# A change to a kernel

A Trainium2 kernel in raw Bass. Each change is traced through the code before it is run; then its result is given, and at the end why.

## The inputs

From the reference program:

~~~python
kernel_name = 'mk_lm_tower_d1_tok_ids1024_r4_f4419e'
~~~

The reference program's inputs, by name, type and shape:

~~~text
x: int32 [64, 128]
L0_tok_emb: float32 [8000, 256]
L0_tok_Wq: float32 [256, 256]
L0_tok_bq: float32 [256]
L0_tok_Wk: float32 [256, 256]
L0_tok_bk: float32 [256]
L0_tok_Wv: float32 [256, 256]
L0_tok_bv: float32 [256]
L0_tok_Wo: float32 [256, 256]
L0_tok_bo: float32 [256]
L0_attn_B_w: float32 [64, 256]
L0_attn_C_w: float32 [256, 64]
L0_attn_gate_w: float32 [256, 256]
L0_attn_gate_b: float32 [256]
L0_attn_log_decay: float32 [256]
L0_ffn_weight: float32 [256, 256]
~~~

## The kernel

This version passes the check below. Parts that the changes do not touch are left out, as marked.

~~~python
from contextlib import ExitStack
import concourse.bass as bass
from concourse import mybir
fp32 = mybir.dt.float32
f32r = mybir.dt.float32r
i32 = mybir.dt.int32
ALU = mybir.AluOpType
ACT = mybir.ActivationFunctionType
AX = mybir.AxisListType
BATCH, SEQ = 64, 128
VOCAB, D = 8000, 256
HEADS = 16
HD = D // HEADS
STATE = 64
P = 128
C = D // P
PAIRS = BATCH // 2
STEPS = 8
HPS = 4
HP = HEADS // 2
VW = 32
HALF = HEADS // 2
VROW = HD + HALF * VW
SUMMED = (3, 4, 5)
AHEAD = 3
EPS = 1e-5
SCALE = HD ** -0.5
def build(nc, x, emb, wqT, bq, wkT, bk, wvT, bv, woT, bo, b_w, c_wT, gate_wT, gate_b, log_decay, ffn_wT, out):
    ctx = ExitStack()
    with ctx:
        def sb(name, shape, dt=fp32):
            return ctx.enter_context(nc.sbuf_tensor(name, shape, dt))
        def bank(name):
            return ctx.enter_context(nc.psum_tensor(name, [P, 512], fp32))
        def sem(name):
            return ctx.enter_context(nc.semaphore(name))
# ... lines 37 to 39 left out
        wk, wq, wv, wg, wo, ws = ([sb(f"{n}{part}", [P, C, D], f32r) for part in "hl"]
                                  for n in ("wk", "wq", "wv", "wg", "wo", "ws"))
        wf_sign = sb("wf_sign", [P, C, D], f32r)
# ... lines 43 to 47 left out
        powers_tok = sb("powers_tok", [P, D])
        earlier_raw, earlier = sb("earlier_raw", [P, SEQ]), sb("earlier", [P, SEQ], f32r)
        ones_col = sb("ones_col", [P, 2])
        gb_row = sb("gb_row", [P, D])
        zero_col, unit_col, eps_col = sb("zero_col", [P, 1]), sb("unit_col", [P, C]), sb("eps_col", [P, 2])
        bv_rows, bo_row = sb("bv_rows", [P, 2, D]), sb("bo_row", [P, D])
# ... lines 54 to 58 left out
        xT, h1T = ([sb(f"{n}{part}", [P, C, 2, SEQ], f32r) for part in "hl"]
                                for n in ("xT", "h1T"))
        ctxT = [[sb(f"ctxT{part}{p}", [P, C, 2, SEQ], f32r) for part in "hl"] for p in range(2)]
# ... lines 62 to 69 left out
        inv_sum, inv_wide = sb("inv_sum", [P, 2, HALF, 2]), sb("inv_wide", [P, 2 * HEADS, HD])
        inv_rows, ctx_feat = sb("inv_rows", [P, C * 2 * SEQ]), sb("ctx_feat", [P, C, 2, SEQ])
        h0 = [sb(f"h0{p}", [P, 2, D]) for p in range(2)]
        h1 = sb("h1", [P, 2, D])
        stats1, stats2 = sb("stats1", [P, 2, 6]), sb("stats2", [P, 2, 6])
        mv1, mv2 = sb("mv1", [P, 2, 2]), sb("mv2", [P, 2, 2])
        ve1, ve2 = sb("ve1", [P, 2]), sb("ve2", [P, 2])
        rs1, rs2 = sb("rs1", [P, 2]), sb("rs2", [P, 2])
        mean_scaled, y_rest = sb("mean_scaled", [P, 2]), sb("y_rest", [P, 2, D])
        ones_rows, sign_row = earlier_raw, sb("sign_row", [P, D])
        gate_in, gate_tanh = sb("gate_in", [P, 2, D]), sb("gate_tanh", [P, 2, D])
        state_mid, state_in = sb("state_mid", [P, 2, D]), sb("state_in", [P, 2, D])
        gate_row, state_row = sb("gate_row", [P, D]), sb("state_row", [P, D])
        gate_bias = sb("gate_bias", [P, 2, D])
        row_mean = sb("row_mean", [P, C + 1])
        state_high, state_low = (sb(f"state_{n}", [P, 2, D], f32r) for n in ("high", "low"))
        gated = sb("gated", [P, 2, D])
# ... lines 87 to 91 left out
        g0, g1, g2, g3 = (bank(f"ps_g{i}") for i in range(4))
# ... lines 93 to 104 left out
        earlier_made, dve_gate, eps_made = sem("earlier_made"), sem("dve_gate"), sem("eps_made")
        col_copied, rs1_done, rs2_done = sem("col_copied"), sem("rs1_done"), sem("rs2_done")
        gathered = [[sem(f"gathered{p}{b}") for b in range(2)] for p in range(2)]
        stored = [sem(f"stored{p}") for p in range(2)]
        pe_x, pe_k, pe_q, pe_v = sem("pe_x"), sem("pe_k"), sem("pe_q"), sem("pe_v")
        pe_scores, pe_pT, pe_pv = sem("pe_scores"), sem("pe_pT"), sem("pe_pv")
        pe_inv, pe_o = sem("pe_inv"), sem("pe_o")
        pe_gate, pe_state, pe_sums, pe_h1T, pe_ffn = (sem("pe_gate"), sem("pe_state"), sem("pe_sums"),
                                                        sem("pe_h1T"), sem("pe_ffn"))
        dve_sum = sem("dve_sum")
        act_x, act_exp, act_pT, act_inv = sem("act_x"), sem("act_exp"), sem("act_pT"), sem("act_inv")
        act_ctxT, act_tanh, act_h1T = sem("act_ctxT"), sem("act_tanh"), sem("act_h1T")
        dve_max, dve_v, dve_inv, dve_ctx = (sem("dve_max"), sem("dve_v"), sem("dve_inv"),
                                                     sem("dve_ctx"))
        dve_h0, dve_st1, dve_mv1, dve_ve1 = (sem("dve_h0"), sem("dve_st1"), sem("dve_mv1"), sem("dve_ve1"))
        pool_h1, dve_st2, dve_mv2, dve_ve2, pool_rest = (sem("pool_h1"), sem("dve_st2"), sem("dve_mv2"), sem("dve_ve2"),
                                                      sem("pool_rest"))
        rest_step, dve_mid, ones_made, signs_summed, sign_copied, dve_scaled, bias_step, pool_bias = sem("rest_step"), sem("dve_mid"), sem("ones_made"), sem("signs_summed"), sem("sign_copied"), sem("dve_scaled"), sem("bias_step"), sem("pool_bias")
        act_khi, act_qhi = sem("act_khi"), sem("act_qhi")
        dve_ctxlo = sem("dve_ctxlo")
        pool_inv = sem("pool_inv")
        dve_klo, dve_qlo, dve_xlo, dve_h1lo = sem("dve_klo"), sem("dve_qlo"), sem("dve_xlo"), sem("dve_h1lo")
        state_highs, state_lows = sem("state_highs"), sem("state_lows")
        dve_in, dve_gated, dve_y = sem("dve_in"), sem("dve_gated"), sem("dve_y")
        block = ctx.enter_context(nc.Block())
        def exists(pair):
            return not isinstance(pair, int) or 0 <= pair < PAIRS
        def await_event(eng, semaphore, per, pair, nth):
            if exists(pair):
                eng.wait_ge(semaphore, pair * per + nth)
        def await_dma(eng, semaphore, pair, par):
            if exists(pair):
                eng.wait_ge(semaphore, pair * 8 + (16 - 8 * par))
        def await_stack(eng, pair, par):
            if exists(pair):
                eng.wait_ge(stacked[par], pair * 72 + (144 - 72 * par))
        def turns(eng, turn, ahead=()):
            for t in range(-2, 6):
                for at, prepare in ahead:
                    if t == at:
                        prepare()
                turn(t, t % 2)
            with eng.Fori(3, PAIRS // 2 - 1) as body:
                turn(body * 2, 0)
                turn(body * 2 + 1, 1)
            for t in range(PAIRS - 2, PAIRS + 4):
                turn(t, t % 2)
        def before(t, s, back):
            return (t, s - back) if s >= back else (t - 1, s - back + STEPS)
        @block.sync
        def _(sp):
            sp.dma_start(x_raw[:], x).then_inc(x_loaded, 16)
            chunked = [w.rearrange("(c p) o -> p c o", p=P)
                       for w in (wkT, wqT, wvT, woT, gate_wT, ffn_wT)]
            for i in range(3):
                sp.dma_start(raw[i][:], chunked[i]).then_inc(raw_loaded[i], 16)
            sp.dma_start(bw_sb[:], b_w).then_inc(w_loaded, 16)
            sp.dma_start(cw_sb[:], c_wT).then_inc(w_loaded, 16)
            for i in range(3):
                sp.wait_ge(w_low, i + 1)
                sp.dma_start(raw[i][:], chunked[3 + i]).then_inc(raw_loaded[i], 16)
            def turn(t, par):
                if exists(t - 4):
                    await_event(sp, dve_y, 1, t - 4, 1)
                    dst = out.rearrange("(n b) p d -> n p b d", b=2)[t - 4]
                    sp.dma_start(dst, y[par][:]).then_inc(stored[par], 16)
                if exists(t + 1):
                    nxt = 1 - par
                    if isinstance(t, int) and t < 1:
                        sp.wait_ge(zeroed, 2 * t + 4)
                    await_event(sp, pe_scores, STEPS, t - 1, STEPS)
                    for half_done, src, rows in ((act_khi, k_high, (0, 1)), (dve_klo, k_low, (2,))):
                        await_event(sp, half_done, C, t + 1, C)
                        for a in range(2):
                            for row in rows:
                                at = slice(64 * a + row, 64 * a + 64, 4)
                                sp.dma_start(k_stack[nxt][at, :, a].bitcast(fp32),
                                             src[64 * a:64 * a + 64].bitcast(fp32)).then_inc(stacked[nxt], 16)
                    for half_done, src, rows in ((act_qhi, q_high, (0, 2)), (dve_qlo, q_low, (1,))):
                        await_event(sp, half_done, C, t + 1, C)
                        for row in rows:
                            sp.dma_start(q_stack[nxt][row:P:4].bitcast(fp32),
                                         src[:].bitcast(fp32)).then_inc(stacked[nxt], 16)
# ... lines 188 to 191 left out
        def _(pool):
# ... lines 193 to 204 left out
            pool.wait_ge(earlier_made, 3)
            nc.gpsimd.memset(ones_rows[:], 1.0).then_inc(ones_made, 1)
            pool.wait_ge(const_step, 3)
            pool.wait_ge(ids_ready, 1)
            def copy_ids(pair, par):
                if not exists(pair):
                    return
                for b in range(2):
                    await_dma(pool, gathered[par][b], pair - 2, par)
                    nc.gpsimd.tensor_copy(id_col[par][b][:],
                                          tok_ids[:, bass.ds(pair * 2 + b, 1)]).then_inc(col_copied, 1)
                await_event(pool, col_copied, 2, pair, 2)
                await_event(pool, pe_x, 1, pair - 2, 1)
            def gather(pair, par):
                if not exists(pair):
                    return
                for b in range(2):
                    nc.gpsimd.indirect_dma_start(
                        x_emb[par][b][:], None, emb,
                        bass.IndirectOffsetOnAxis(ap=id_col[par][b][:], axis=0)).then_inc(gathered[par][b], 16)
            def scale(pair, ve, rs, rs_done):
                nc.gpsimd.tensor_tensor(rs[:], ve[:], neg_half[:], ALU.pow).then_inc(rs_done, 1)
            def turn(t, par):
                if exists(t - 2):
                    await_event(pool, dve_ve1, 1, t - 2, 1)
                    await_event(pool, dve_in, 1, t - 3, 1)
                    await_event(pool, dve_gate, 1, t - 3, 1)
                    scale(t - 2, ve1, rs1, rs1_done)
                copy_ids(t + 2, par)
                if exists(t - 3):
                    await_event(pool, dve_gated, 1, t - 3, 1)
                    await_event(pool, pool_rest, 1, t - 4, 1)
                    await_event(pool, pe_h1T, 1, t - 4, 1)
                    nc.gpsimd.tensor_tensor(h1[:], gated[:], h0[1 - par][:], ALU.add).then_inc(pool_h1, 1)
                if exists(t - 1):
                    await_event(pool, dve_inv, 1, t - 1, 1)
                    await_event(pool, pe_inv, 1, t - 2, 1)
                    nc.gpsimd.tensor_tensor(
                        inv_wide[:], inv_sum[:].rearrange("p b i a -> p (b i a)").unsqueeze(2).to_broadcast([P, 2 * HEADS, HD]),
                        ones_col[:, 0:1].unsqueeze(1).to_broadcast([P, 2 * HEADS, HD]), ALU.mult).then_inc(pool_inv, 1)
                if exists(t - 2):
                    await_event(pool, rs1_done, 1, t - 2, 1)
                    nc.gpsimd.tensor_tensor(gate_bias[:], gate_row[:].unsqueeze(1).to_broadcast([P, 2, D]),
                                            rs1[:].unsqueeze(2).to_broadcast([P, 2, D]), ALU.mult).then_inc(bias_step, 1)
                    await_event(pool, bias_step, 1, t - 2, 1)
                    nc.gpsimd.tensor_tensor(gate_bias[:], gate_bias[:], gb_row[:].unsqueeze(1).to_broadcast([P, 2, D]),
                                            ALU.add).then_inc(pool_bias, 1)
                if exists(t - 3):
                    await_event(pool, dve_ve2, 1, t - 3, 1)
                    await_event(pool, dve_y, 1, t - 4, 1)
                    scale(t - 3, ve2, rs2, rs2_done)
                if exists(t - 2):
                    await_event(pool, dve_in, 1, t - 2, 1)
                    await_event(pool, pe_sums, 1, t - 3, 1)
                    nc.gpsimd.tensor_tensor(state_high[:], state_in[:], ones_col[:].unsqueeze(2).to_broadcast([P, 2, D]),
                                            ALU.mult).then_inc(state_highs, 1)
                    await_event(pool, state_highs, 1, t - 2, 1)
                    nc.gpsimd.tensor_tensor(state_low[:], state_in[:], state_high[:].bitcast(fp32),
                                            ALU.subtract).then_inc(state_lows, 1)
                gather(t + 2, par)
                if exists(t - 3):
                    await_event(pool, dve_scaled, 1, t - 3, 1)
                    nc.gpsimd.tensor_tensor(y_rest[:], sign_row[:].unsqueeze(1).to_broadcast([P, 2, D]),
                                            mean_scaled[:].unsqueeze(2).to_broadcast([P, 2, D]), ALU.mult).then_inc(rest_step, 1)
                    await_event(pool, rest_step, 1, t - 3, 1)
                    nc.gpsimd.tensor_tensor(y_rest[:], h1[:], y_rest[:], ALU.subtract).then_inc(pool_rest, 1)
                if isinstance(t, int) and t < 0:
                    nc.gpsimd.memset(k_stack[par][:].bitcast(fp32), 0.0).then_inc(zeroed, 1)
                    nc.gpsimd.memset(q_stack[par][:].bitcast(fp32), 0.0).then_inc(zeroed, 1)
            turns(pool, turn)
        @block.scalar
        def _(act):
# ... lines 277 to 282 left out
            def high_part(dst, src):
                nc.scalar.copy(dst[:], src[:]).then_inc(w_high, 1)
# ... lines 285 to 295 left out
            def turn_weights():
                nc.scalar.activation(e_ld[:], ld_col[:], ACT.Exp, scale=-1.0).then_inc(exp_ld, 1)
                act.wait_ge(wo_flipped, 1)
                nc.scalar.copy(wo_turned[:].rearrange("p k f -> p (k f)"), ps_c[:]).then_inc(turned_copied, 1)
                high_part(wo[0], raw[0])
            def prepare():
                act.wait_ge(fold_made, 1)
                high_part(wg[0], ps_c)
                act.wait_ge(fold_made, 2)
                high_part(ws[0], g1)
            def turn(t, par):
                def exponentials(s):
                    if exists(t):
                        await_event(act, dve_max, STEPS, t, s + 1)
                        p2, s2 = before(t, s, 2)
                        await_event(act, pe_pT, STEPS, p2, s2 + 1)
                        if s - 2 in SUMMED:
                            await_event(act, dve_sum, len(SUMMED), t, s - 2 - SUMMED[0] + 1)
                        for j in range(HPS):
                            at = s % 4 * HPS + j
                            taken = None if s in SUMMED else row_sum[par][:, s // 4, at:at + 1]
                            last = nc.scalar.activation(probs[s % 2][:, j], ps_s[s % 2][:, j * SEQ:j * SEQ + SEQ],
                                                        ACT.Exp, bias=neg_max[s % 2][:, j:j + 1], accum_out=taken)
                        last.then_inc(act_exp, 1)
                def move_probsT(s):
                    pair, st = before(t, s, 2)
                    if exists(pair):
                        await_event(act, pe_pT, STEPS, pair, st + 1)
                        await_event(act, pe_pv, 1, pair - (2 if st < AHEAD else 1), 1)
                        vp = par if s >= 2 else 1 - par
                        nc.scalar.copy(probsT[st][vp if st < AHEAD else 0][:], ps_t[:]).then_inc(act_pT, 1)
                def move_inverse(pair):
                    if exists(pair):
                        await_event(act, pe_inv, 1, pair, 1)
                        await_event(act, dve_ctx, 1, pair - 1, 1)
                        nc.scalar.copy(inv_rows[:], g2[:]).then_inc(act_inv, 1)
                def move_ctx(pair):
                    if exists(pair):
                        await_event(act, dve_ctx, 1, pair, 1)
                        await_event(act, pe_o, 1, pair - 2, 1)
                        await_event(act, pe_gate, 1, pair - 2, 1)
                        await_event(act, pe_state, 1, pair - 2, 1)
                        nc.scalar.copy(ctxT[1 - par][0][:], ctx_feat[:]).then_inc(act_ctxT, 1)
                def move_block(pair, dst, src, filled, freed, done):
                    if exists(pair):
                        await_event(act, filled, 1, pair, 1)
                        await_event(act, freed, 1, pair - 1, 1)
                        nc.scalar.copy(dst[:], src[:]).then_inc(done, 1)
                move_probsT(0)
                exponentials(0)
                move_block(t + 1, xT[0], g3, pe_x, pe_v, act_x)
                move_probsT(1)
                exponentials(1)
                move_probsT(2)
                exponentials(2)
                move_probsT(3)
                if exists(t + 1):
                    if isinstance(t, int) and t == -1:
                        turn_weights()
                    await_event(act, pe_k, 1, t + 1, 1)
                    await_event(act, dve_klo, C, t, C)
                    await_stack(act, t, par)
                    for c in range(C):
# ... lines 359 to 385 left out
        def _(dve):
# ... lines 387 to 402 left out
            def low_part(part, src, n):
                dve.wait_ge(w_high, n)
                nc.vector.tensor_tensor(part[1][:], src, part[0][:].bitcast(fp32), ALU.subtract).then_inc(w_low, 1)
# ... lines 406 to 413 left out
            dve.wait_ge(small_loaded, 112)
            nc.vector.tensor_reduce(row_mean[:, C:C + 1], bo_row[:], axis=AX.X, op=ALU.add).then_inc(means_made, 1)
            dve.wait_ge(means_made, 2)
            for c in range(C):
                nc.vector.scalar_tensor_tensor(wo_cent[:, c], row_mean[:, c:c + 1].to_broadcast([P, D]), -1.0 / D,
                                               raw[0][:, c], ALU.mult, ALU.add).then_inc(wo_centred, 1)
            nc.vector.scalar_tensor_tensor(bo_cent, row_mean[:, C:C + 1].to_broadcast([P, D]), -1.0 / D, bo_row[:],
                                           ALU.mult, ALU.add).then_inc(wo_centred, 1)
            def turn_weights():
                dve.wait_ge(wo_flipped, 1)
                nc.vector.tensor_copy(bo_turned[:, :, 0:P], ps_t[:, D:2 * D].rearrange("p (k f) -> p k f", k=C)).then_inc(turned_copied, 1)
                dve.wait_ge(exp_ld, 1)
                nc.vector.tensor_tensor(e_ld1[:], e_ld[:], unit_col[:], ALU.add).then_inc(prep_step, 1)
                dve.wait_ge(prep_step, 5)
                nc.vector.reciprocal(decay[:], e_ld1[:]).then_inc(prep_step, 1)
                dve.wait_ge(prep_step, 6)
                for c in range(C):
                    nc.vector.tensor_tensor_scan(powers[:, c, 1:SEQ], decay[:, c:c + 1].to_broadcast([P, SEQ - 1]),
                                                 zero_col[:].to_broadcast([P, SEQ - 1]), powers[:, c, 0:1],
                                                 ALU.mult, ALU.add).then_inc(powers_made, 1)
                low_part(wo, raw[0][:], 4)
                dve.wait_ge(raw_loaded[2], 32)
                dve.wait_ge(w_low, 4)
                nc.vector.tensor_scalar(raw[0][:], raw[2][:], 0.0, None, ALU.is_lt).then_inc(prep_step, 1)
                dve.wait_ge(prep_step, 7)
                nc.vector.scalar_tensor_tensor(wf_sign[:], raw[2][:], 0.0, raw[0][:], ALU.is_gt,
                                               ALU.subtract).then_inc(prep_done, 1)
            def prepare():
                dve.wait_ge(fold_made, 1)
                nc.vector.tensor_copy(gate_row[:], g3[:, 0:D]).then_inc(rows_copied, 1)
                dve.wait_ge(powers_turned, 1)
                nc.vector.tensor_copy(powers_tok[:], ps_t[:, 0:D]).then_inc(powers_made, 1)
                low_part(wg, ps_c[:].rearrange("p (c o) -> p c o", c=C), 5)
                dve.wait_ge(fold_made, 2)
                nc.vector.tensor_copy(state_row[:], g2[:, 0:D]).then_inc(rows_copied, 1)
                low_part(ws, g1[:].rearrange("p (c o) -> p c o", c=C), 6)
                dve.wait_ge(powers_made, 3)
                dve.wait_ge(rows_copied, 2)
            def copy_sign_row():
                dve.wait_ge(signs_summed, 1)
                nc.vector.tensor_copy(sign_row[:], g3[:, 0:D]).then_inc(sign_copied, 1)
            def turn(t, par):
                def maxima(s):
                    if exists(t):
                        await_event(dve, pe_scores, STEPS, t, s + 1)
                        p2, s2 = before(t, s, 2)
                        await_event(dve, act_exp, STEPS, p2, s2 + 1)
                        nc.vector.tensor_reduce(neg_max[s % 2][:], ps_s[s % 2][:].rearrange("p (h k) -> p h k", h=HPS),
                                                axis=AX.X, op=ALU.max, negate=True).then_inc(dve_max, 1)
                def low_features(pair, parts, block, high_done, freed, done):
                    if exists(pair):
                        await_event(dve, high_done, 1, pair, 1)
                        await_event(dve, freed, 1, pair - 1, 1)
                        nc.vector.tensor_tensor(parts[1][:].rearrange("p c b s -> p (c b s)"), block[:],
                                                parts[0][:].rearrange("p c b s -> p (c b s)").bitcast(fp32),
                                                ALU.subtract).then_inc(done, 1)
                def norm_stats(pair, h, done_h, stats, done_st):
                    await_event(dve, done_h, 1, pair, 1)
                    for b in range(2):
                        nc.vector.bn_stats(stats[:, b], h[:, b]).then_inc(done_st, 1)
                def await_stats(pair, done_st, used):
                    await_event(dve, used, 1, pair - 1, 1)
                    await_event(dve, done_st, 2, pair, 2)
                def norm_moments(stats, mv, ve, done_mv, done_ve, pair):
                    for b in range(2):
                        nc.vector.bn_aggr(mv[:, b], stats[:, b]).then_inc(done_mv, 1)
                    await_event(dve, done_mv, 2, pair, 2)
                    nc.vector.tensor_tensor(ve[:], mv[:, :, 1], eps_col[:], ALU.add).then_inc(done_ve, 1)
                def sums(s):
                    if exists(t):
                        await_event(dve, act_exp, STEPS, t, s + 1)
                        nc.vector.tensor_reduce(row_sum[par][:, s // 4, s % 4 * HPS:s % 4 * HPS + HPS], probs[s % 2][:],
                                                axis=AX.X, op=ALU.add).then_inc(dve_sum, 1)
                def invert_sums():
                    if exists(t - 1):
                        await_event(dve, act_exp, STEPS, t - 1, STEPS)
                        await_event(dve, dve_sum, len(SUMMED), t - 1, len(SUMMED))
                        await_event(dve, pool_inv, 1, t - 2, 1)
                        nc.vector.reciprocal(inv_sum[:].rearrange("p b i a -> p b a i"),
                                             row_sum[1 - par][:].rearrange("p b (a i) -> p b a i", a=2)).then_inc(dve_inv, 1)
                def normalise_context():
                    if exists(t - 1):
                        await_event(dve, pe_pv, 1, t - 1, 1)
                        await_event(dve, act_inv, 1, t - 1, 1)
                        await_event(dve, dve_ctxlo, 1, t - 2, 1)
                        nc.vector.tensor_tensor(ctx_feat[:].rearrange("p c b s -> p (c b s)"), ps_c[:], inv_rows[:],
                                                ALU.mult).then_inc(dve_ctx, 1)
                def split_low(low, block, bias, high, high_done, done):
                    await_event(dve, high_done, C, t + 1, C)
                    await_stack(dve, t, par)
                    for c in range(C):
                        nc.vector.scalar_tensor_tensor(low[:, c], block[:, c * 256:c * 256 + 256], bias[:, c:c + 1],
                                                       high[:, c].bitcast(fp32), ALU.add,
                                                       ALU.subtract).then_inc(done, 1)
                if exists(t - 2):
                    await_event(dve, pe_o, 1, t - 2, 1)
                    nc.vector.tensor_tensor(h0[par][:], g2[:].rearrange("p (b d) -> p b d", b=2),
                                            bo_row[:].unsqueeze(1).to_broadcast([P, 2, D]),
                                            ALU.add).then_inc(dve_h0, 1)
                    norm_stats(t - 2, h0[par], dve_h0, stats1, dve_st1)
                if exists(t - 2):
                    await_stats(t - 2, dve_st1, rs1_done)
                maxima(0)
                if exists(t - 2):
                    norm_moments(stats1, mv1, ve1, dve_mv1, dve_ve1, t - 2)
                if exists(t - 3):
                    await_event(dve, pe_sums, 1, t - 3, 1)
                    await_event(dve, act_tanh, 1, t - 3, 1)
                    nc.vector.scalar_tensor_tensor(gated[:], gate_tanh[:], 1.0,
                                                   g0[:].rearrange("p (b d) -> p b d", b=2), ALU.add,
                                                   ALU.mult).then_inc(dve_gated, 1)
                if exists(t):
                    await_event(dve, pe_v, 1, t, 1)
                    await_event(dve, pe_pv, 1, t - 2, 1)
                    nc.vector.tensor_tensor(
                        v_wide[par][:, :, :, HD:VROW].rearrange("p b a (i w) -> p (b a) i w", w=VW)[:, :, :, 0:HD],
                        g2[:].rearrange("p (n i w) -> p n i w", n=4, w=HD),
                        bv_rows[:].rearrange("p b (a i w) -> p (b a) i w", a=2, w=HD),
                        ALU.add).then_inc(dve_v, 1)
                maxima(1)
                low_features(t + 1, xT, g3, act_x, pe_v, dve_xlo)
                invert_sums()
                if exists(t - 3):
                    norm_stats(t - 3, h1, pool_h1, stats2, dve_st2)
                maxima(2)
                if exists(t - 4):
                    await_event(dve, pe_ffn, 1, t - 4, 1)
                    await_event(dve, pool_rest, 1, t - 4, 1)
                    await_dma(dve, stored[par], t - 6, par)
                    for b in range(2):
                        last = nc.vector.scalar_tensor_tensor(y[par][:, b], g1[:, b * D:b * D + D], rs2[:, b:b + 1],
                                                              y_rest[:, b], ALU.mult, ALU.add)
                    last.then_inc(dve_y, 1)
                if exists(t - 3):
                    await_stats(t - 3, dve_st2, dve_scaled)
                if exists(t - 2):
                    await_event(dve, pe_state, 1, t - 2, 1)
                    nc.vector.tensor_tensor(state_mid[:], g0[:].rearrange("p (b d) -> p b d", b=2),
                                            state_row[:].unsqueeze(1).to_broadcast([P, 2, D]), ALU.add).then_inc(dve_mid, 1)
                if exists(t - 3):
                    norm_moments(stats2, mv2, ve2, dve_mv2, dve_ve2, t - 3)
                maxima(3)
                if exists(t - 2):
                    await_event(dve, dve_mid, 1, t - 2, 1)
                    await_event(dve, rs1_done, 1, t - 2, 1)
                    await_event(dve, state_lows, 1, t - 3, 1)
                    for b in range(2):
# ... lines 561 to 598 left out
        def _(pe):
            def mm(dst, lhsT, rhs, first=True, last=True):
                return nc.tensor.matmul(dst, lhsT, rhs, start=first, stop=last)
# ... lines 602 to 619 left out
            def prepare():
                pe.wait_ge(powers_made, 2)
                for c in range(C):
                    last = nc.tensor.transpose(ps_t[:, c * P:c * P + P], powers[:, c], ident[:])
                last.then_inc(powers_turned, 1)
                pe.wait_ge(turned_copied, 2)
                pe.wait_ge(raw_loaded[1], 32)
                pe.wait_ge(dve_klo, C)
                for dst, rows, src in ((ps_c, g3, raw[1]), (g1, g2, ws_raw)):
                    for c in range(C):
                        for k in range(C):
                            mm(dst[:, c * D:c * D + D], wo_turned[:, k, c * P:c * P + P], src[:, k], k == 0, k == C - 1)
                    for k in range(C):
                        last = mm(rows[:, 0:D], bo_turned[:, k, 0:P], src[:, k], k == 0, k == C - 1)
                    last.then_inc(fold_made, 1)
# ... lines 635 to 645 left out
            PARTS = ((0, 0), (0, 1), (1, 0))
            def feature_major(dst, weight, src, done):
                for c in range(C):
                    terms = [(k, w, x) for k in range(C) for w, x in PARTS]
                    for n, (k, w, x) in enumerate(terms):
                        last = mm(dst[:, c * 256:c * 256 + 256], weight[w][:, k, c * P:c * P + P],
                                  src[x][:, k].rearrange("p b s -> p (b s)"), n == 0, n == len(terms) - 1)
                last.then_inc(done, 1)
            def token_major(dst, weight, src, parts, done):
                for b in range(2):
                    at = dst[:, b * D:b * D + D]
                    terms = [(src[x][:, k, b], weight[w][:, k]) for k in range(C) for w, x in parts]
                    for n, (tokens, columns) in enumerate(terms):
                        last = mm(at, tokens, columns, n == 0, n == len(terms) - 1)
                last.then_inc(done, 1)
            def to_features(dst, src, done):
                for c in range(C):
                    for b in range(2):
                        at = (2 * c + b) * SEQ
                        last = nc.tensor.transpose(dst[:, at:at + SEQ], src(b)[:, c * P:c * P + P], ident[:])
                last.then_inc(done, 1)
            def turn(t, par):
                def scores(s):
                    if not exists(t):
                        return
                    b, g = divmod(s, 4)
                    if s == 0:
                        await_stack(pe, t, par)
                    for c in range(C):
                        last = mm(ps_s[s % 2][:, c * 256:c * 256 + 256], q_stack[par][:, 2 * g + c, b * SEQ:b * SEQ + SEQ],
                                  k_stack[par][:, 2 * g + c, :, b * SEQ:b * SEQ + SEQ])
                    last.then_inc(pe_scores, 1)
                def turn_probs(s):
                    pair, st = before(t, s, 2)
                    if not exists(pair):
                        return
                    await_event(pe, act_exp, STEPS, pair, st + 1)
                    p1, s1 = before(pair, st, 1)
                    await_event(pe, act_pT, STEPS, p1, s1 + 1)
                    for j in range(HPS):
                        last = nc.tensor.transpose(ps_t[:, j * SEQ:j * SEQ + SEQ], probs[st % 2][:, j], ident[:])
                    last.then_inc(pe_pT, 1)
                def context(pair, vp):
                    if not exists(pair):
                        return
# ... lines 691 to 703 left out
                    last.then_inc(pe_pv, 1)
                def invert_rows(dst):
                    await_event(pe, pool_inv, 1, t - 1, 1)
                    for c in range(C):
                        for b in range(2):
                            at = (2 * c + b) * SEQ
                            last = nc.tensor.transpose(
                                dst[:, at:at + SEQ],
                                inv_wide[:, HEADS * b + HALF * c:HEADS * b + HALF * c + HALF].rearrange("p h d -> p (h d)"),
                                ident[:])
                    last.then_inc(pe_inv, 1)
                def await_first(*events):
                    for semaphore, per, pair, nth in events:
                        if exists(pair):
                            await_event(pe, semaphore, per, pair, nth)
                            return
                def attention(s):
                    turn_probs(s)
                    scores(s)
                if exists(t - 4):
                    await_event(pe, dve_h1lo, 1, t - 4, 1)
                    await_first((dve_gate, 1, t - 3, 1), (dve_y, 1, t - 5, 1))
                    token_major(g1, [wf_sign], h1T, [(0, 0), (0, 1)], pe_ffn)
                attention(0)
                if exists(t):
                    if isinstance(t, int) and t == 0:
                        pe.wait_ge(rows_copied, 2)
                    await_first((dve_h0, 1, t - 2, 1), (dve_v, 1, t - 1, 1))
                    token_major(g2, wv, xT, PARTS, pe_v)
                if exists(t + 1):
                    for b in range(2):
                        await_dma(pe, gathered[1 - par][b], t + 1, 1 - par)
                    await_first((dve_h1lo, 1, t - 4, 1), (dve_klo, C, t, C))
                    to_features(g3, lambda b: x_emb[1 - par][b], pe_x)
                attention(1)
                if exists(t - 2):
                    await_first((dve_gated, 1, t - 3, 1), (dve_qlo, C, t, C))
                    token_major(g0, ws, ctxT[par], PARTS, pe_state)
                attention(2)
# ... lines 743 to 750 left out
                if exists(t - 1):
                    await_first((dve_v, 1, t, 1), (dve_h0, 1, t - 2, 1))
                    invert_rows(g2)
                if exists(t + 1):
                    await_event(pe, dve_xlo, 1, t + 1, 1)
                    await_first((dve_mid, 1, t - 2, 1), (dve_qlo, C, t, C))
                    feature_major(g0, wq, xT, pe_q)
                attention(5)
                if exists(t - 3):
                    await_event(pe, pool_h1, 1, t - 3, 1)
                    await_first((dve_klo, C, t + 1, C), (dve_h1lo, 1, t - 4, 1))
                    to_features(g3, lambda b: h1[:, b], pe_h1T)
                if exists(t - 2):
                    await_first((dve_y, 1, t - 4, 1), (dve_gate, 1, t - 3, 1))
                    token_major(g1, wg, ctxT[par], PARTS, pe_gate)
                attention(6)
                if exists(t - 1):
                    await_event(pe, dve_ctxlo, 1, t - 1, 1)
                    token_major(g2, wo, ctxT[1 - par], PARTS, pe_o)
                attention(7)
                if exists(t - 2):
                    await_event(pe, state_lows, 1, t - 2, 1)
                    await_first((dve_qlo, C, t + 1, C), (dve_mid, 1, t - 2, 1))
                    mm(g0[:], earlier[:], state_high[:].rearrange("p b d -> p (b d)"), True, False)
                    mm(g0[:], earlier[:], state_low[:].rearrange("p b d -> p (b d)"), False, True).then_inc(pe_sums, 1)
            turns(pe, turn, ((0, prepare), (1, await_prepared)))
def kernel(x, L0_tok_emb, L0_tok_Wq, L0_tok_bq, L0_tok_Wk, L0_tok_bk, L0_tok_Wv, L0_tok_bv, L0_tok_Wo, L0_tok_bo,
           L0_attn_B_w, L0_attn_C_w, L0_attn_gate_w, L0_attn_gate_b, L0_attn_log_decay, L0_ffn_weight):
# ... lines 779 to 781 left out
    def turned(w):
        return np.ascontiguousarray(np.asarray(w).T)
    def column(b):
        return turned(np.asarray(b).reshape(C, P))
# ... lines 786 to 798 left out
    args = [nc.dram_tensor(n, a.shape, mybir.dt.from_np(a.dtype), kind="ExternalInput").ap() for n, a in arrays.items()]
    out = nc.dram_tensor("out_0", (BATCH, SEQ, D), fp32, kind="ExternalOutput").ap()
# ... lines 801 to 804 left out
~~~

## The check

Each version is built for the chip and then run in the instruction-level simulator with its race detector on. The run must end, and the outputs must be finite and agree with the reference within bounds. A version can fail by a data race, a semaphore race, a deadlock, NaN or inf, wrong values, a read of memory that it has not written, or a refusal by the build. The simulator fills memory that was never written with NaN and refuses most reads of bytes that still belong to an earlier tile.

## Change 1, to the kernel above

~~~diff
--- before.py
+++ after.py
@@ -117,7 +117,7 @@
         dve_max, dve_v, dve_inv, dve_ctx = (sem("dve_max"), sem("dve_v"), sem("dve_inv"),
                                                      sem("dve_ctx"))
         dve_h0, dve_st1, dve_mv1, dve_ve1 = (sem("dve_h0"), sem("dve_st1"), sem("dve_mv1"), sem("dve_ve1"))
-        pool_h1, dve_st2, dve_mv2, dve_ve2, pool_rest = (sem("pool_h1"), sem("dve_st2"), sem("dve_mv2"), sem("dve_ve2"),
+        h1_made, dve_st2, dve_mv2, dve_ve2, pool_rest = (sem("h1_made"), sem("dve_st2"), sem("dve_mv2"), sem("dve_ve2"),
                                                       sem("pool_rest"))
         rest_step, dve_mid, ones_made, signs_summed, sign_copied, dve_scaled, bias_step, pool_bias = sem("rest_step"), sem("dve_mid"), sem("ones_made"), sem("signs_summed"), sem("sign_copied"), sem("dve_scaled"), sem("bias_step"), sem("pool_bias")
         act_khi, act_qhi = sem("act_khi"), sem("act_qhi")
@@ -148,7 +148,7 @@
                 turn(body * 2, 0)
                 turn(body * 2 + 1, 1)
             for t in range(PAIRS - 2, PAIRS + 4):
-                turn(t, t % 2)
+                turn(t, t % 2, t >= PAIRS)
         def before(t, s, back):
             return (t, s - back) if s >= back else (t - 1, s - back + STEPS)
         @block.sync
@@ -163,7 +163,7 @@
             for i in range(3):
                 sp.wait_ge(w_low, i + 1)
                 sp.dma_start(raw[i][:], chunked[3 + i]).then_inc(raw_loaded[i], 16)
-            def turn(t, par):
+            def turn(t, par, closing=False):
                 if exists(t - 4):
                     await_event(sp, dve_y, 1, t - 4, 1)
                     dst = out.rearrange("(n b) p d -> n p b d", b=2)[t - 4]
@@ -224,7 +224,37 @@
                         bass.IndirectOffsetOnAxis(ap=id_col[par][b][:], axis=0)).then_inc(gathered[par][b], 16)
             def scale(pair, ve, rs, rs_done):
                 nc.gpsimd.tensor_tensor(rs[:], ve[:], neg_half[:], ALU.pow).then_inc(rs_done, 1)
-            def turn(t, par):
+            def turn(t, par, closing=False):
+                if closing:
+                    if exists(t - 1):
+                        await_event(pool, dve_inv, 1, t - 1, 1)
+                        await_event(pool, pe_inv, 1, t - 2, 1)
+                        nc.gpsimd.tensor_tensor(
+                            inv_wide[:], inv_sum[:].rearrange("p b i a -> p (b i a)").unsqueeze(2).to_broadcast([P, 2 * HEADS, HD]),
+                            ones_col[:, 0:1].unsqueeze(1).to_broadcast([P, 2 * HEADS, HD]), ALU.mult).then_inc(pool_inv, 1)
+                    if exists(t - 2):
+                        await_event(pool, dve_ve1, 1, t - 2, 1)
+                        await_event(pool, dve_in, 1, t - 3, 1)
+                        await_event(pool, dve_gate, 1, t - 3, 1)
+                        scale(t - 2, ve1, rs1, rs1_done)
+                    if exists(t - 2):
+                        await_event(pool, rs1_done, 1, t - 2, 1)
+                        nc.gpsimd.tensor_tensor(gate_bias[:], gate_row[:].unsqueeze(1).to_broadcast([P, 2, D]),
+                                                rs1[:].unsqueeze(2).to_broadcast([P, 2, D]), ALU.mult).then_inc(bias_step, 1)
+                        await_event(pool, bias_step, 1, t - 2, 1)
+                        nc.gpsimd.tensor_tensor(gate_bias[:], gate_bias[:], gb_row[:].unsqueeze(1).to_broadcast([P, 2, D]),
+                                                ALU.add).then_inc(pool_bias, 1)
+                    if exists(t - 3):
+                        await_event(pool, dve_ve2, 1, t - 3, 1)
+                        await_event(pool, dve_y, 1, t - 4, 1)
+                        scale(t - 3, ve2, rs2, rs2_done)
+                    if exists(t - 3):
+                        await_event(pool, dve_scaled, 1, t - 3, 1)
+                        nc.gpsimd.tensor_tensor(y_rest[:], sign_row[:].unsqueeze(1).to_broadcast([P, 2, D]),
+                                                mean_scaled[:].unsqueeze(2).to_broadcast([P, 2, D]), ALU.mult).then_inc(rest_step, 1)
+                        await_event(pool, rest_step, 1, t - 3, 1)
+                        nc.gpsimd.tensor_tensor(y_rest[:], h1[:], y_rest[:], ALU.subtract).then_inc(pool_rest, 1)
+                    return
                 if exists(t - 2):
                     await_event(pool, dve_ve1, 1, t - 2, 1)
                     await_event(pool, dve_in, 1, t - 3, 1)
@@ -235,7 +265,7 @@
                     await_event(pool, dve_gated, 1, t - 3, 1)
                     await_event(pool, pool_rest, 1, t - 4, 1)
                     await_event(pool, pe_h1T, 1, t - 4, 1)
-                    nc.gpsimd.tensor_tensor(h1[:], gated[:], h0[1 - par][:], ALU.add).then_inc(pool_h1, 1)
+                    nc.gpsimd.tensor_tensor(h1[:], gated[:], h0[1 - par][:], ALU.add).then_inc(h1_made, 1)
                 if exists(t - 1):
                     await_event(pool, dve_inv, 1, t - 1, 1)
                     await_event(pool, pe_inv, 1, t - 2, 1)
@@ -303,7 +333,7 @@
                 high_part(wg[0], ps_c)
                 act.wait_ge(fold_made, 2)
                 high_part(ws[0], g1)
-            def turn(t, par):
+            def turn(t, par, closing=False):
                 def exponentials(s):
                     if exists(t):
                         await_event(act, dve_max, STEPS, t, s + 1)
@@ -341,6 +371,23 @@
                         await_event(act, filled, 1, pair, 1)
                         await_event(act, freed, 1, pair - 1, 1)
                         nc.scalar.copy(dst[:], src[:]).then_inc(done, 1)
+                if closing:
+                    move_probsT(0)
+                    move_probsT(1)
+                    move_block(t - 3, h1T[0], g3, pe_h1T, pe_ffn, act_h1T)
+                    move_probsT(2)
+                    move_probsT(3)
+                    move_inverse(t - 1)
+                    move_ctx(t - 1)
+                    move_probsT(4)
+                    move_probsT(5)
+                    move_probsT(6)
+                    if exists(t - 2):
+                        await_event(act, dve_gate, 1, t - 2, 1)
+                        await_event(act, dve_gated, 1, t - 3, 1)
+                        nc.scalar.activation(gate_tanh[:], gate_in[:], ACT.Tanh, scale=0.5).then_inc(act_tanh, 1)
+                    move_probsT(7)
+                    return
                 move_probsT(0)
                 exponentials(0)
                 move_block(t + 1, xT[0], g3, pe_x, pe_v, act_x)
@@ -432,13 +479,13 @@
                                                  zero_col[:].to_broadcast([P, SEQ - 1]), powers[:, c, 0:1],
                                                  ALU.mult, ALU.add).then_inc(powers_made, 1)
                 low_part(wo, raw[0][:], 4)
+            def prepare():
                 dve.wait_ge(raw_loaded[2], 32)
                 dve.wait_ge(w_low, 4)
                 nc.vector.tensor_scalar(raw[0][:], raw[2][:], 0.0, None, ALU.is_lt).then_inc(prep_step, 1)
                 dve.wait_ge(prep_step, 7)
                 nc.vector.scalar_tensor_tensor(wf_sign[:], raw[2][:], 0.0, raw[0][:], ALU.is_gt,
                                                ALU.subtract).then_inc(prep_done, 1)
-            def prepare():
                 dve.wait_ge(fold_made, 1)
                 nc.vector.tensor_copy(gate_row[:], g3[:, 0:D]).then_inc(rows_copied, 1)
                 dve.wait_ge(powers_turned, 1)
@@ -452,7 +499,7 @@
             def copy_sign_row():
                 dve.wait_ge(signs_summed, 1)
                 nc.vector.tensor_copy(sign_row[:], g3[:, 0:D]).then_inc(sign_copied, 1)
-            def turn(t, par):
+            def turn(t, par, closing=False):
                 def maxima(s):
                     if exists(t):
                         await_event(dve, pe_scores, STEPS, t, s + 1)
@@ -505,6 +552,81 @@
                         nc.vector.scalar_tensor_tensor(low[:, c], block[:, c * 256:c * 256 + 256], bias[:, c:c + 1],
                                                        high[:, c].bitcast(fp32), ALU.add,
                                                        ALU.subtract).then_inc(done, 1)
+                if closing:
+                    if exists(t - 3):
+                        await_event(dve, pe_sums, 1, t - 3, 1)
+                        await_event(dve, act_tanh, 1, t - 3, 1)
+                        nc.vector.scalar_tensor_tensor(gated[:], gate_tanh[:], 1.0,
+                                                       g0[:].rearrange("p (b d) -> p b d", b=2), ALU.add,
+                                                       ALU.mult).then_inc(dve_gated, 1)
+                        await_event(dve, pool_rest, 1, t - 4, 1)
+                        await_event(dve, pe_h1T, 1, t - 4, 1)
+                        await_event(dve, dve_gated, 1, t - 3, 1)
+                        nc.vector.tensor_tensor(h1[:], gated[:], h0[1 - par][:], ALU.add).then_inc(h1_made, 1)
+                    if exists(t - 2):
+                        await_event(dve, pe_o, 1, t - 2, 1)
+                        nc.vector.tensor_tensor(h0[par][:], g2[:].rearrange("p (b d) -> p b d", b=2),
+                                                bo_row[:].unsqueeze(1).to_broadcast([P, 2, D]),
+                                                ALU.add).then_inc(dve_h0, 1)
+                        norm_stats(t - 2, h0[par], dve_h0, stats1, dve_st1)
+                    if exists(t - 2):
+                        await_stats(t - 2, dve_st1, rs1_done)
+                    invert_sums()
+                    if exists(t - 2):
+                        norm_moments(stats1, mv1, ve1, dve_mv1, dve_ve1, t - 2)
+                    if exists(t - 4):
+                        await_event(dve, pe_ffn, 1, t - 4, 1)
+                        await_event(dve, pool_rest, 1, t - 4, 1)
+                        await_dma(dve, stored[par], t - 6, par)
+                        for b in range(2):
+                            last = nc.vector.scalar_tensor_tensor(y[par][:, b], g1[:, b * D:b * D + D], rs2[:, b:b + 1],
+                                                                  y_rest[:, b], ALU.mult, ALU.add)
+                        last.then_inc(dve_y, 1)
+                    if exists(t - 3):
+                        await_stats(t - 3, dve_st2, dve_scaled)
+                    if exists(t - 3):
+                        norm_stats(t - 3, h1, h1_made, stats2, dve_st2)
+                    if exists(t - 3):
+                        norm_moments(stats2, mv2, ve2, dve_mv2, dve_ve2, t - 3)
+                    if exists(t - 2):
+                        await_event(dve, pe_state, 1, t - 2, 1)
+                        nc.vector.tensor_tensor(state_mid[:], g0[:].rearrange("p (b d) -> p b d", b=2),
+                                                state_row[:].unsqueeze(1).to_broadcast([P, 2, D]), ALU.add).then_inc(dve_mid, 1)
+                    if exists(t - 2):
+                        await_event(dve, dve_mid, 1, t - 2, 1)
+                        await_event(dve, rs1_done, 1, t - 2, 1)
+                        await_event(dve, state_lows, 1, t - 3, 1)
+                        for b in range(2):
+                            last = nc.vector.scalar_tensor_tensor(state_in[:, b], state_mid[:, b], rs1[:, b:b + 1], powers_tok[:],
+                                                                  ALU.mult, ALU.mult)
+                        last.then_inc(dve_in, 1)
+                        await_event(dve, dve_in, 1, t - 2, 1)
+                        await_event(dve, pe_sums, 1, t - 3, 1)
+                        nc.vector.tensor_copy(state_high[:], state_in[:]).then_inc(state_highs, 1)
+                        await_event(dve, state_highs, 1, t - 2, 1)
+                        nc.vector.tensor_tensor(state_low[:], state_in[:], state_high[:].bitcast(fp32),
+                                                ALU.subtract).then_inc(state_lows, 1)
+                    low_features(t - 3, h1T, g3, act_h1T, pe_ffn, dve_h1lo)
+                    normalise_context()
+                    if exists(t - 3):
+                        await_event(dve, rs2_done, 1, t - 3, 1)
+                        await_event(dve, pool_rest, 1, t - 4, 1)
+                        nc.vector.tensor_tensor(mean_scaled[:], mv2[:, :, 0], rs2[:], ALU.mult).then_inc(dve_scaled, 1)
+                    if exists(t - 1):
+                        await_event(dve, act_ctxT, 1, t - 1, 1)
+                        await_event(dve, pe_gate, 1, t - 3, 1)
+                        await_event(dve, pe_state, 1, t - 3, 1)
+                        nc.vector.tensor_tensor(ctxT[1 - par][1][:], ctx_feat[:], ctxT[1 - par][0][:].bitcast(fp32),
+                                                ALU.subtract).then_inc(dve_ctxlo, 1)
+                    if exists(t - 2):
+                        await_event(dve, pe_gate, 1, t - 2, 1)
+                        await_event(dve, pool_bias, 1, t - 2, 1)
+                        await_event(dve, act_tanh, 1, t - 3, 1)
+                        for b in range(2):
+                            last = nc.vector.scalar_tensor_tensor(gate_in[:, b], g1[:, b * D:b * D + D], rs1[:, b:b + 1],
+                                                                  gate_bias[:, b], ALU.mult, ALU.add)
+                        last.then_inc(dve_gate, 1)
+                    return
                 if exists(t - 2):
                     await_event(dve, pe_o, 1, t - 2, 1)
                     nc.vector.tensor_tensor(h0[par][:], g2[:].rearrange("p (b d) -> p b d", b=2),
@@ -534,7 +656,7 @@
                 low_features(t + 1, xT, g3, act_x, pe_v, dve_xlo)
                 invert_sums()
                 if exists(t - 3):
-                    norm_stats(t - 3, h1, pool_h1, stats2, dve_st2)
+                    norm_stats(t - 3, h1, h1_made, stats2, dve_st2)
                 maxima(2)
                 if exists(t - 4):
                     await_event(dve, pe_ffn, 1, t - 4, 1)
@@ -664,7 +786,7 @@
                         at = (2 * c + b) * SEQ
                         last = nc.tensor.transpose(dst[:, at:at + SEQ], src(b)[:, c * P:c * P + P], ident[:])
                 last.then_inc(done, 1)
-            def turn(t, par):
+            def turn(t, par, closing=False):
                 def scores(s):
                     if not exists(t):
                         return
@@ -720,6 +842,42 @@
                 def attention(s):
                     turn_probs(s)
                     scores(s)
+                if closing:
+                    attention(0)
+                    if exists(t - 4):
+                        await_event(pe, dve_h1lo, 1, t - 4, 1)
+                        await_first((dve_gate, 1, t - 3, 1), (dve_y, 1, t - 5, 1))
+                        token_major(g1, [wf_sign], h1T, [(0, 0), (0, 1)], pe_ffn)
+                    if exists(t - 2):
+                        await_first((dve_gated, 1, t - 3, 1), (dve_qlo, C, t, C))
+                        token_major(g0, ws, ctxT[par], PARTS, pe_state)
+                    if exists(t - 3):
+                        await_event(pe, h1_made, 1, t - 3, 1)
+                        await_first((dve_klo, C, t + 1, C), (dve_h1lo, 1, t - 4, 1))
+                        to_features(g3, lambda b: h1[:, b], pe_h1T)
+                    attention(1)
+                    if exists(t - 1):
+                        await_first((dve_v, 1, t, 1), (dve_h0, 1, t - 2, 1))
+                        invert_rows(g2)
+                    attention(2)
+                    attention(3)
+                    attention(4)
+                    context(t - 1, 1 - par)
+                    if exists(t - 2):
+                        await_first((dve_y, 1, t - 4, 1), (dve_gate, 1, t - 3, 1))
+                        token_major(g1, wg, ctxT[par], PARTS, pe_gate)
+                    attention(5)
+                    attention(6)
+                    if exists(t - 1):
+                        await_event(pe, dve_ctxlo, 1, t - 1, 1)
+                        token_major(g2, wo, ctxT[1 - par], PARTS, pe_o)
+                    if exists(t - 2):
+                        await_event(pe, state_lows, 1, t - 2, 1)
+                        await_first((dve_qlo, C, t + 1, C), (dve_mid, 1, t - 2, 1))
+                        mm(g0[:], earlier[:], state_high[:].rearrange("p b d -> p (b d)"), True, False)
+                        mm(g0[:], earlier[:], state_low[:].rearrange("p b d -> p (b d)"), False, True).then_inc(pe_sums, 1)
+                    attention(7)
+                    return
                 if exists(t - 4):
                     await_event(pe, dve_h1lo, 1, t - 4, 1)
                     await_first((dve_gate, 1, t - 3, 1), (dve_y, 1, t - 5, 1))
@@ -757,7 +915,7 @@
                     feature_major(g0, wq, xT, pe_q)
                 attention(5)
                 if exists(t - 3):
-                    await_event(pe, pool_h1, 1, t - 3, 1)
+                    await_event(pe, h1_made, 1, t - 3, 1)
                     await_first((dve_klo, C, t + 1, C), (dve_h1lo, 1, t - 4, 1))
                     to_features(g3, lambda b: h1[:, b], pe_h1T)
                 if exists(t - 2):
~~~

### Trace

1. The diff, hunk by hunk.
- Semaphore `pool_h1` is renamed `h1_made`.
- `turns`: the last six turns pass `t >= PAIRS`, so t = 32 to 35 are closing turns (PAIRS = 32).
- SP `turn` gains an unused `closing`.
- Pool closing branch: writes `inv_wide`, `rs1`, `gate_bias`, `rs2`, `y_rest`. It drops the `h1` add, the `state_high`/`state_low` split, `copy_ids` and `gather`.
- Pool's ordinary `h1` add increments `h1_made`.
- ACT `turn` signature, then a closing branch: `probsT`, `h1T[0]` from g3, `inv_rows` from g2, `ctxT`, `gate_tanh`.
- DVE: the `wf_sign` pair (`raw[0]`, `raw[2]`, `prep_step`, `prep_done`) moves from `turn_weights` to the head of `prepare`.
- DVE signature, then a closing branch: `gated`, `h1`, `h0`, `inv_sum`, both norms, `y`, `state_mid`, `state_in`, `state_high`, `state_low`, `h1T[1]`, `ctx_feat`, `mean_scaled`, `ctxT[..][1]`, `gate_in`.
- DVE ordinary `norm_stats` waits on `h1_made`.
- PE signature, then a closing branch reordering uses of g0 to g3, `ps_t`, `ps_c`.
- PE ordinary wait renamed.

2. Closing turns, with numbers. t = 32, par 0: pairs t-1 = 31, t-2 = 30, t-3 = 29, t-4 = 28. t = 33: t-2 = 31, t-3 = 30, t-4 = 29. t = 34: t-3 = 31, t-4 = 30. t = 35: t-4 = 31 only. Turns -2 to 31, including the `Fori` body, take `closing=False` and run as before, the moved `wf_sign` pair apart. The rename is applied at every printed use.

3. The order of the second norm on DVE. The ordinary turn runs `norm_stats(t - 3, h1, ...)` first and `await_stats(t - 3, dve_st2, dve_scaled)` afterwards. The closing branch has:
`await_stats(t - 3, dve_st2, dve_scaled)`, then `norm_stats(t - 3, h1, h1_made, stats2, dve_st2)`, then `norm_moments(stats2, mv2, ve2, ...)`.
Does the wait now stand before its own producer?

4. Counting `dve_st2`. `await_stats` contains `await_event(dve, done_st, 2, pair, 2)`, which is `wait_ge(dve_st2, pair * 2 + 2)`. The increments come from `nc.vector.bn_stats(stats[:, b], h[:, b]).then_inc(done_st, 1)`, two per pair, on DVE.
- First trip, t = 3, pair 0: increments to 2, then waits for 2.
- Middle trip, t = 18, pair 15: increments to 32, waits for 32.
- Last ordinary trip, t = 31, pair 28: increments to 58, waits for 58.
- First closing trip, t = 32, pair 29: waits for 29 * 2 + 2 = 60 while the count is 58. The two `bn_stats` that give 59 and 60 follow the wait in DVE's own stream.
The ordinary counts match the waits exactly, so no other incrementer exists in the passing code, and the diff adds none on another engine. The Trainium skill, page "PSUM — Partial Sum Buffer", states that the VectorE queue is strict FIFO. DVE therefore stops at this wait for ever, on every schedule that reaches it.

5. What DVE runs in t = 32 before that wait, and whether it faults earlier.
- `gated` write: waits `pe_sums` >= 30 and `act_tanh` >= 30, both produced in turn 31. The previous reader is Pool's `h1` add for pair 28 at t = 31. Is that read ordered before the write? `pe_sums` 30 follows `state_lows` 30, which Pool issues after the add. Directly: PE waited `h1_made` >= 29 at t = 31 before the `pe_sums` matmuls, and DVE waited the same in `norm_stats(28)`. The read is complete.
- `h1` write on DVE: reads `gated` after `dve_gated` >= 30, and `h0[1]`, written at t = 31 for pair 29 and waited through `dve_h0`. Earlier readers of `h1`: Pool's `y_rest` subtract (`pool_rest` >= 29), PE transposes (`pe_h1T` >= 29), and `bn_stats` for pair 28 (waited `dve_st2` >= 58). All operands are fp32 SBUF starting at partition 0, legal for VectorE. `h1_made` goes 29 to 30 with the incrementing engine changing; Pool's 29th increment was already waited on by DVE, so the count is unambiguous.
- `h0[0]` write: waits `pe_o` >= 31 (turn 31). Its previous reader is Pool's add for pair 28 (`h0[1 - par]`, par 1), covered by `h1_made` >= 29.
- `invert_sums`: waits `act_exp` >= 256, `dve_sum` >= 96, `pool_inv` >= 31, all from turn 31.
- `y[0]` write: waits `pe_ffn` >= 29, which PE gives in its closing turn after `dve_h1lo` >= 29 and `dve_gate` >= 30, both from turn 31.
DVE reaches the wait of step 4 with no fault found on the way.

6. Other engines in t = 32, up to where they stall.
- PE `pe_state` overwrites g0 after `dve_gated` >= 30, the completion of DVE's read of g0.
- PE `to_features(g3, ...)`: `dve_klo` for pair 33 does not exist, so `await_first` falls to `dve_h1lo` >= 29, DVE's last g3 read of turn 31, itself after ACT's `act_h1T`.
- PE `invert_rows(g2)`: pair 32 does not exist, so it waits `dve_h0` >= 31, DVE's read of g2.
- ACT `move_block(29, h1T[0], g3, ...)` waits `pe_h1T` >= 30 and `pe_ffn` >= 29, the reader of `h1T`. `move_inverse(31)` waits `pe_inv` >= 32 and `dve_ctx` >= 31.
- Pool `inv_wide` waits `dve_inv` >= 32 and `pe_inv` >= 31. `rs1` waits `dve_ve1` >= 31, `dve_in` and `dve_gate` >= 30. `gate_bias` is last read by DVE's `gate_in`, covered by that `dve_gate` wait.
- The stalls: Pool at `dve_ve2` >= 30, ACT in `move_ctx` at `dve_ctx` >= 32, PE at `dve_ctxlo` >= 32 if `context` lets it through, SP at `dve_y` >= 30 in t = 33. Each needs DVE work behind the blocked wait.

7. The moved `wf_sign` pair. It keeps `raw_loaded[2]` >= 32, `w_low` >= 4 and `prep_step` >= 7. `w_low` 4 is the `low_part(wo, raw[0][:], 4)` read of `raw[0]`, itself after `w_high` 4. No `prep_step` increment is printed between the old and new positions, so 7 still names the `is_lt` write. Could the delay of `prep_done` form an early cycle? The first printed reader of `wf_sign` in the turns is at t = 4, after PE's `await_prepared` at t = 1. The call sites of `prepare` and `turn_weights`, and the waiters on `prep_done`, are left out. Such a cycle would also be a hang.

8. Code behind the blocked wait. The DVE `tensor_copy(state_high[:], state_in[:])` writes an f32r SBUF tile; DVE already writes f32r in `low_part` and `wf_sign`, and no printed rule forbids the copy. It waits `pe_sums` >= 30 for the earlier reader. Had the wait passed, `bn_aggr` would read `stats2` with no wait after `bn_stats`, but that point is never reached.

9. Weighing. The wait for `dve_st2` >= 60 with the count at 58 is certain on every schedule at t = 32. No earlier race appears in the printed lines, and a build refusal of the f32r copy is a minor possibility. The forecast is a deadlock in the first closing turn.

Verdict before the run: it deadlocks (chance of passing: 2 in 100).

### Result

The version deadlocked.

~~~text
DeadlockException: Deadlock detected!
simulate(): machine quiescent with 29 timeline(s) still parked — deadlock:
  core 0 I-1806: parked on SemWait { wait: SyncWait { sync_type: semaphore, id: 168, ant_name: Some("dve_ctx"), wait_mode: sem_ge_imm, wait_value: Some(32), wait_reg: None }, receive_overhead_ns: 4 }
  core 0 I-264: parked on SemWait { wait: SyncWait { sync_type: semaphore, id: 198, ant_name: Some("dve_y"), wait_mode: sem_ge_imm, wait_value: Some(30), wait_reg: None }, receive_overhead_ns: 0 }
  core 0 I-2891: parked on SemWait { wait: SyncWait { sync_type: semaphore, id: 174, ant_name: Some("dve_st2"), wait_mode: sem_ge_imm, wait_value: Some(60), wait_reg: None }, receive_overhead_ns: 11 }
  core 0 I-5171: parked on SemWait { wait: SyncWait { sync_type: semaphore, id: 188, ant_name: Some("dve_ctxlo"), wait_mode: sem_ge_imm, wait_value: Some(32), wait_reg: None }, receive_overhead_ns: 29 }
  core 0 I-677: parked on SemWait { wait: SyncWait { sync_
~~~

## Trying a fix

Steps 3 and 4 found it: I-2891 is DVE parked on `dve_st2` >= 60 at 58, before its own `bn_stats`. The `dve_ctx`, `dve_y` and `dve_ctxlo` parks follow, as step 6 says. The statistics must precede `await_stats`, which must precede `norm_moments`. The message is cut.

~~~diff
--- before.py
+++ after.py
@@ -584,7 +584,7 @@
                         last.then_inc(dve_y, 1)
                     if exists(t - 3):
+                        norm_stats(t - 3, h1, h1_made, stats2, dve_st2)
+                    if exists(t - 3):
                         await_stats(t - 3, dve_st2, dve_scaled)
-                    if exists(t - 3):
-                        norm_stats(t - 3, h1, h1_made, stats2, dve_st2)
                     if exists(t - 3):
                         norm_moments(stats2, mv2, ve2, dve_mv2, dve_ve2, t - 3)
~~~

The two `bn_stats` now raise `dve_st2` to 60 before the wait, and `bn_aggr` starts only after it, so the hidden read of `stats2` is guarded too. All counts stay the same. Following turns 32 to 35 through the four compute engines finds no further cycle. The left-out body of `context`, the moved `wf_sign` pair and the f32r copy of `state_high` remain as risks, which are small beside the cured fault. Chance of passing: 85 in 100.

The patched version passed the check.

The pass confirms the cause; the patched version was not run on a chip. The swap cures the fault and adds no wait beyond those the change wrote. It gives up nothing: the closing branch still runs the second norm after `y`. The first norm's calls there already stand in the right order, so no other printed place needs mending. The run also lets through what the forecast held as risks: `context`, `wf_sign` and the f32r copy.

## Why change 1 failed

The rule comes from the code: a wait cannot stand, in one instruction stream, ahead of an increment without which its count is not reached. Before the change, program order protected these lines, with `norm_stats` ahead of `await_stats` in every turn that ran them.

A chip would hang too (not run): the Trainium skill, page "Debugging Trainium Hangs", lists unsatisfiable semaphore waits as a cause of hangs.

The trace in hindsight. Steps 3 and 4 decided it and hold. Step 6's stalls of ACT, PE and SP match the message; the Pool stall on `dve_ve2` is not in the printed part.

The failing run already settles two doubts: moving the `wf_sign` pair caused no early cycle, and the build accepted the f32r `tensor_copy`. Step 8's second fault, `bn_aggr` with no wait after `bn_stats`, is absent from the patched version, where `await_stats` lies between them.

Left-out lines carried the `act_tanh`, `dve_gate` and `dve_h1lo` producers in steps 5 and 6, and step 7's numbering of `w_low` and `prep_step`. Step 4's exclusion of another incrementer rested on the passing code's counts.

To carry over. When one engine's turn is rewritten in a new order, find the incrementer of every wait on a semaphore that the same engine raises, and compute the count at the first reordered trip to confirm that the increment is issued before the wait.
